# Prologue reordering: weight splitting interleaved with the first LayerNorm and partly moved from the Vector engine to GpSimd

A Trainium2 kernel in raw Bass, reviewed for correctness before it was run.

## The reference

~~~python
import numpy as np
import jax
import jax.numpy as jnp
def _softmax(x, axis=-1):
    return jax.nn.softmax(x, axis=axis)
def _gelu(x):
    return jax.nn.gelu(x, approximate=True)
def _silu(x):
    return jax.nn.silu(x)
def _sigmoid(x):
    return jax.nn.sigmoid(x)
def _layernorm(x, axis=-1, eps=1e-05):
    m = jnp.mean(x, axis=axis, keepdims=True)
    v = jnp.var(x, axis=axis, keepdims=True)
    return (x - m) / jnp.sqrt(v + eps)
def _scatter_add(tgt, idx, src, axis=0):
    return tgt.at[idx].add(src)
def _segment_sum(src, seg, n):
    return jax.ops.segment_sum(src, seg, n)
kernel_name = 'mk_prb_d1_jaxref_r4_01d94d'
def setup_inputs(seed: int=0):
    np.random.seed(seed)
    _w = jnp.asarray
    def _L0_attn_setup():
        import jax, jax.numpy as jnp
        import numpy as np
        B, N, E, H = (2, 512, 256, 8)
        HID = 256
        D = HID // H
        EPS = 1e-08
        def rms_norm(x, scale):
            rms = jnp.linalg.norm(x, axis=-1, keepdims=True) * x.shape[-1] ** (-0.5)
            return scale * (x / (rms + EPS))
        key = jax.random.key(seed)
        ks = jax.random.split(key, 12)
        s = 0.02
        return {'x': jax.random.normal(ks[0], (B, N, E), jnp.float32), 'Wq': jax.random.normal(ks[1], (HID, E), jnp.float32) * s, 'bq': jnp.zeros((HID,), jnp.float32), 'Wk': jax.random.normal(ks[2], (HID, E), jnp.float32) * s, 'bk': jnp.zeros((HID,), jnp.float32), 'Wv': jax.random.normal(ks[3], (HID, E), jnp.float32) * s, 'bv': jnp.zeros((HID,), jnp.float32), 'Wu': jax.random.normal(ks[4], (HID, E), jnp.float32) * s, 'bu': jnp.zeros((HID,), jnp.float32), 'Wo': jax.random.normal(ks[5], (E, HID), jnp.float32) * s, 'bo': jnp.zeros((E,), jnp.float32), 'scale': jnp.ones((HID,), jnp.float32)}
    _L0_attn_in = _L0_attn_setup()
    def _L0_ffn_setup():
        import jax, jax.numpy as jnp
        import numpy as np
        B, T, D, E, H = (8, 512, 256, 8, 64)
        LN_EPS = 1e-05
        key = jax.random.key(seed)
        ks = jax.random.split(key, 4)
        return {'x': jax.random.normal(ks[0], (B, T, D), dtype=jnp.float32), 'Wg': jax.random.normal(ks[1], (E, D), dtype=jnp.float32) * 0.02, 'ln_scale': jnp.ones((E, D), dtype=jnp.float32), 'ln_bias': jnp.zeros((E, D), dtype=jnp.float32), 'W1': jax.random.normal(ks[2], (E, D, H), dtype=jnp.float32) * 0.02, 'b1': jnp.zeros((E, H), dtype=jnp.float32), 'W2': jax.random.normal(ks[3], (E, H, D), dtype=jnp.float32) * 0.02, 'b2': jnp.zeros((E, D), dtype=jnp.float32)}
    _L0_ffn_in = _L0_ffn_setup()
    _d = {'L0_attn_x': _L0_attn_in['x'], 'L0_attn_Wq': _L0_attn_in['Wq'], 'L0_attn_bq': _L0_attn_in['bq'], 'L0_attn_Wk': _L0_attn_in['Wk'], 'L0_attn_bk': _L0_attn_in['bk'], 'L0_attn_Wv': _L0_attn_in['Wv'], 'L0_attn_bv': _L0_attn_in['bv'], 'L0_attn_Wu': _L0_attn_in['Wu'], 'L0_attn_bu': _L0_attn_in['bu'], 'L0_attn_Wo': _L0_attn_in['Wo'], 'L0_attn_bo': _L0_attn_in['bo'], 'L0_attn_scale': _L0_attn_in['scale'], 'L0_ffn_Wg': _L0_ffn_in['Wg'], 'L0_ffn_ln_scale': _L0_ffn_in['ln_scale'], 'L0_ffn_ln_bias': _L0_ffn_in['ln_bias'], 'L0_ffn_W1': _L0_ffn_in['W1'], 'L0_ffn_b1': _L0_ffn_in['b1'], 'L0_ffn_W2': _L0_ffn_in['W2'], 'L0_ffn_b2': _L0_ffn_in['b2']}
    _x0 = _d['L0_attn_x']
    _d['L0_attn_x'] = jax.random.normal(jax.random.fold_in(jax.random.key(seed), 1), (2, 2048, 256), dtype=_x0.dtype)
    del _x0
    return _d
def reference(L0_attn_x, L0_attn_Wq, L0_attn_bq, L0_attn_Wk, L0_attn_bk, L0_attn_Wv, L0_attn_bv, L0_attn_Wu, L0_attn_bu, L0_attn_Wo, L0_attn_bo, L0_attn_scale, L0_ffn_Wg, L0_ffn_ln_scale, L0_ffn_ln_bias, L0_ffn_W1, L0_ffn_b1, L0_ffn_W2, L0_ffn_b2):
    def _L0_attn_ref(x, Wq, bq, Wk, bk, Wv, bv, Wu, bu, Wo, bo, scale):
        import jax, jax.numpy as jnp
        import numpy as np
        B, N, E, H = (2, 512, 256, 8)
        HID = 256
        D = HID // H
        EPS = 1e-08
        def rms_norm(x, scale):
            rms = jnp.linalg.norm(x, axis=-1, keepdims=True) * x.shape[-1] ** (-0.5)
            return scale * (x / (rms + EPS))
        n = x.shape[-2]
        q = x @ Wq.T + bq
        u = x @ Wu.T + bu
        k = x @ Wk.T + bk
        v = x @ Wv.T + bv
        u = jax.nn.silu(u)
        v = jax.nn.silu(v)
        to_heads = lambda t: t.reshape(*t.shape[:-1], H, D).swapaxes(-3, -2)
        q, k, v = map(to_heads, (q, k, v))
        q = jax.nn.elu(q)
        k = jax.nn.elu(k)
        mask = jnp.tril(jnp.ones((n, n), q.dtype))
        energy = jnp.einsum('bhnd,bhmd->bhnm', q, k) * mask
        out = jnp.einsum('bhnm,bhmd->bhnd', energy, v)
        out = out.swapaxes(-3, -2).reshape(*x.shape[:-1], HID)
        out = rms_norm(out, scale)
        out = u * out
        return out @ Wo.T + bo
    def _L0_ffn_ref(x, Wg, ln_scale, ln_bias, W1, b1, W2, b2):
        import jax, jax.numpy as jnp
        import numpy as np
        B, T, D, E, H = (8, 512, 256, 8, 64)
        LN_EPS = 1e-05
        Bs, Ts, Ds = x.shape
        xt = x.reshape(Bs * Ts, Ds)
        logits = xt @ Wg.T
        top1 = jnp.argmax(logits, axis=-1)
        mu = jnp.mean(xt, axis=-1, keepdims=True)
        var = jnp.mean(jnp.square(xt - mu), axis=-1, keepdims=True)
        xhat = (xt - mu) * jax.lax.rsqrt(var + LN_EPS)
        n_experts = Wg.shape[0]
        def body(y, p):
            s_e, b_e, w1, bb1, w2, bb2, eid = p
            h = jax.nn.gelu((xhat * s_e + b_e) @ w1 + bb1, approximate=False)
            out = h @ w2 + bb2
            mask = (top1 == eid)[:, None].astype(out.dtype)
            return (y + mask * out, None)
        y0 = jnp.zeros_like(xt)
        y, _ = jax.lax.scan(body, y0, (ln_scale, ln_bias, W1, b1, W2, b2, jnp.arange(n_experts)))
        return y.reshape(Bs, Ts, Ds)
    x = L0_attn_x
    xn = _layernorm(x, axis=-1)
    x = x + _L0_attn_ref(xn, L0_attn_Wq, L0_attn_bq, L0_attn_Wk, L0_attn_bk, L0_attn_Wv, L0_attn_bv, L0_attn_Wu, L0_attn_bu, L0_attn_Wo, L0_attn_bo, L0_attn_scale) + _L0_ffn_ref(xn, L0_ffn_Wg, L0_ffn_ln_scale, L0_ffn_ln_bias, L0_ffn_W1, L0_ffn_b1, L0_ffn_W2, L0_ffn_b2)
    return x
_drawn_inputs = setup_inputs
def setup_inputs(seed=0):
    import zlib
    import numpy as np
    out = dict(_drawn_inputs(seed))
    spreads = {'L0_attn_bq': (0.0, 0.596),
     'L0_attn_bk': (0.0, 0.1),
     'L0_attn_bv': (0.0, 0.1),
     'L0_attn_bu': (0.0, 0.446),
     'L0_attn_bo': (0.0, 0.1),
     'L0_attn_scale': (1.0, 0.6),
     'L0_ffn_ln_scale': (1.0, 0.6),
     'L0_ffn_ln_bias': (0.0, 2.0),
     'L0_ffn_b1': (0.0, 0.8),
     'L0_ffn_b2': (0.0, 0.1)}
    factors = {}
    for name, (base, spread) in spreads.items():
        noise = np.random.default_rng([zlib.crc32(name.encode()), seed]).standard_normal(out[name].shape)
        drawn = base * np.exp(spread * noise) if base else spread * noise
        out[name] = jnp.asarray(drawn.astype(out[name].dtype))
    for name, factor in factors.items():
        out[name] = (out[name] * factor).astype(out[name].dtype)
    return out
~~~

## The kernel before

This version passed the check below.

Parts that the change does not touch are left out, as marked.

~~~python
import concourse.bass as bass
from concourse import mybir
from contextlib import ExitStack
F32 = mybir.dt.float32
F32R = mybir.dt.float32r
BF16 = mybir.dt.bfloat16
ALU = mybir.AluOpType
ACT = mybir.ActivationFunctionType
AX = mybir.AxisListType
B, T, D = 2, 2048, 256
HEADS, DH = 8, 32
NE, HE = 8, 64
NE_LO = 32
P = 128
CH = 4
NT = CH * P
STEPS = B * T // NT
KT = D // P
HPG = P // DH
MT = NE * HE // P
LN_EPS = 1e-5
RMS_EPS = 1e-8
OFF = -1e30
ENGINES = ("pe", "act", "dve", "pool")
class Counts:
    def __init__(self, me, eng, sems, body=None):
        self.me, self.eng, self.sems, self.body = me, eng, sems, body
        self.count = {n: 0 for n in sems}
        self.start = {n: 0 for n in sems}
        self.marks = {}
        self.i = None
        self.waited = {}
        self.scaled = {}
    def value(self, sem, count):
        if self.i is None:
            return count
        return self.scaled[sem] + (self.start[sem] + count)
    def wait(self, *names, apart=False):
        issued = False
        for name in names:
# ... lines 41 to 43 left out
            if self.me and count > self.waited.get(sem, -10 ** 9):
                self.waited[sem] = count
                if self.i is not None or count > 0:
                    self.eng.wait_ge(self.sems[sem], self.value(sem, count))
                    issued = True
                    if self.me == "sp" and self.i is not None:
                        self.eng.sem_inc(self.apart["sp"], 1)
        if apart and issued and self.me != "sp" and self.i is not None:
            self.eng.sem_inc(self.apart[self.me], 1)
    def op(self, who, issue, after=(), mark=None, apart=False):
        ins = None
        if who == self.me:
            self.wait(*after, apart=apart)
            ins = issue(self.eng)
        if mark:
            if ins is not None:
                ins.then_inc(self.sems[who], 1)
            self.count[who] += 1
            self.marks[mark] = (who, self.count[who])
    def dma(self, who, sem, issue, after=(), n=1):
        if who == self.me:
            self.wait(*after, apart=True)
            for ins in issue(self.eng):
# ... lines 67 to 69 left out
    def loop(self, times, body):
# ... lines 71 to 88 left out
        else:
            body()
            self.found = {"count": dict(self.count), "marks": dict(self.marks)}
            per = self.count
        self.i, self.waited = None, {}
        last = {n: before[n] + (times - 1) * per[n] for n in self.sems}
        self.marks = {name: (sem, count + last[sem]) for name, (sem, count) in self.marks.items()}
        self.count = {n: before[n] + times * per[n] for n in self.sems}
def build(nc, ins, out):
    ctx = ExitStack()
    with ctx:
        def sb(name, shape, dt=F32):
            return ctx.enter_context(nc.sbuf_tensor(name, shape, dt))
        def bank(name):
            return ctx.enter_context(nc.psum_tensor(name, [P, 512], F32))
# ... lines 104 to 110 left out
        expert_off = sb("expert_off", [P, NE, HE], BF16)
        w_hi = sb("w_hi", [P, KT, 4, D], F32R)
        w_lo = sb("w_lo", [P, KT, 4, D], F32R)
        wo_hi = sb("wo_hi", [P, KT, D], F32R)
        wo_lo = sb("wo_lo", [P, KT, D], F32R)
# ... lines 116 to 125 left out
        h_bias = sb("h_bias", [P, MT])
        x_in = [sb(f"x_in{b}", [P, CH, D]) for b in (0, 1)]
        xn = sb("xn", [P, CH, D])
        xn_hi = sb("xn_hi", [P, KT, NT], F32R)
        xn_lo = sb("xn_lo", [P, KT, NT], F32R)
# ... lines 131 to 158 left out
        onehot = sb("onehot", [P, CH, P])
        logit = sb("logit", [P, CH, NE])
        hit = sb("hit", [P, CH, NE])
        top = sb("top", [P, CH])
        win = sb("win", [P, CH])
        ssq = sb("ssq", [P, NT])
        stats = [sb(f"stats{j}", [P, CH, 6]) for j in (0, 1)]
        mv = [sb(f"mv{j}", [P, CH, 2]) for j in (0, 1)]
        eps_var = [sb(f"eps_var{j}", [P, CH]) for j in (0, 1)]
        neg_mean = [sb(f"neg_mean{j}", [P, CH]) for j in (0, 1)]
        rstd = [sb(f"rstd{j}", [P, CH]) for j in (0, 1)]
        shift = [sb(f"shift{j}", [P, CH]) for j in (0, 1)]
        ms = sb("ms", [P, CH])
        rms = sb("rms", [P, CH])
        rinv = sb("rinv", [P, CH])
        w_raw = {"k": energy[0][:, 0, :], "v": energy[0][:, 1, :], "q": energy[1][:, 0, :], "u": energy[1][:, 1, :]}
        w1_raw, w2_raw = x_res[:, :, :].rearrange("p c d -> p (c d)"), g[:, :, :].rearrange("p k n -> p (k n)")
        wo_raw, b2_raw = o[:, 0:KT, :].rearrange("p c d -> p (c d)"), kv_new
        w1_sc, wo_sc = yf[:, :, :], h[0]
        ring = [bank(f"ring{r}") for r in range(3)]
        e_bank = [bank(f"energy_bank{t}") for t in range(KT)]
        o_bank = [bank(f"att_bank{t}") for t in range(KT)]
        kv_bank = bank("kv_bank")
        dma_sems = ["w_k", "w_v", "w_q", "w_u", "w_o", "w_1", "w_2", "w_small", "x_even", "x_odd", "heads",
                    "res", "store"]
        sems = {n: ctx.enter_context(nc.semaphore(f"s_{n}")) for n in list(ENGINES) + dma_sems}
        apart = {n: ctx.enter_context(nc.semaphore(f"s_apart_{n}")) for n in ("dve", "pool", "sp")}
        x_steps = ins["x"].rearrange("b (i c p) d -> i b p c d", c=CH, p=P)
        out_steps = out.rearrange("b (i c p) d -> i b p c d", c=CH, p=P)
        def f32(ap):
            return ap.bitcast(F32)
        def schedule(c):
            op, dma = c.op, c.dma
            turn = [0]
            def next_bank():
                r = turn[0] % len(ring)
                turn[0] += 1
                return ring[r], f"ring{r} free"
            def split(dst_hi, dst_lo, src, after, free, name, who="dve"):
                op("act", lambda e: e.activation(dst_hi, src, ACT.Copy), after=after, mark=f"{name} hi")
                op(who, lambda e: e.tensor_tensor(dst_lo, src, f32(dst_hi), ALU.subtract),
                   after=(f"{name} hi",), mark=f"{name} split")
                if free:
                    c.marks[free] = c.marks[f"{name} split"]
            def load_x(i, b):
                dma("sp", ("x_even", "x_odd")[b], lambda e: [e.dma_start(x_in[b][:, :, :], x_steps[i, b])],
                    after=(f"xh{b} transposed",))
            def norm(b, j, src, dst, src_ready, dst_free, who):
                def stat(e):
                    for k in range(CH):
                        last = e.bn_stats(stats[j][:, k, :], src[:, k, :])
                    return last
                op("dve", stat, after=src_ready, mark=f"stats{j}")
                def aggr(e):
                    for k in range(CH):
                        last = e.bn_aggr(mv[j][:, k, :], stats[j][:, k, :])
                    return last
                op("dve", aggr, after=(f"stats{j}", f"norm{j} scalars"), mark=f"mv{j}", apart=True)
                op("pool", lambda e: e.tensor_scalar(eps_var[j][:, :], mv[j][:, :, 1], LN_EPS, 1.0, ALU.add, ALU.mult),
                   after=(f"mv{j}",), mark=f"eps_var{j}", apart=True)
                op("pool", lambda e: e.tensor_scalar(neg_mean[j][:, :], mv[j][:, :, 0], -1.0, 1.0, ALU.mult, ALU.mult),
                   mark=f"neg_mean{j}")
                op("pool", lambda e: e.tensor_tensor(rstd[j][:, :], eps_var[j][:, :], inv_half_pow[:, :], ALU.pow),
                   after=(f"eps_var{j}",), mark=f"rstd{j}")
                op("pool", lambda e: e.tensor_tensor(shift[j][:, :], neg_mean[j][:, :], rstd[j][:, :], ALU.mult),
                   after=(f"rstd{j}", f"neg_mean{j}"), mark=f"norm{j} scalars")
                def apply(e):
                    for k in range(CH):
                        last = e.tensor_scalar(dst[:, k, :], src[:, k, :], rstd[j][:, k:k + 1], shift[j][:, k:k + 1],
                                               ALU.mult, ALU.add)
                    return last
                op(who, apply, after=(f"norm{j} scalars",) + dst_free, mark=f"norm{j} done", apart=(who == "pool"))
            def norm_x(b, who="pool"):
                norm(b, 0, x_in[b], xn, (("x_even", "x_odd")[b],), ("xn transposed",), who)
            def norm_again(b, who="pool"):
                norm(b, 1, xn, x_in[b], ("norm0 done",), (), who)
                c.marks[f"xh{b} ready"] = c.marks["norm1 done"]
            def transpose_tokens(src, t, name, ready, done=None):
                bk, free = next_bank()
                def go(e):
                    for k in range(CH):
                        last = e.transpose(bk[:, k * P:(k + 1) * P], src[:, k, t * P:(t + 1) * P], ident[:, :])
                    return last
                op("pe", go, after=(ready, free), mark=name)
                return bk, free
            def transpose_xn(t):
                bk, free = transpose_tokens(xn, t, f"xn T{t}", "norm0 done")
                c.marks["xn transposed"] = c.marks[f"xn T{t}"]
                split(xn_hi[:, t, :], xn_lo[:, t, :], bk[:, :], (f"xn T{t}", "projected"), free, f"xnT{t}")
            def transpose_xh(b, t):
                bk, free = transpose_tokens(x_in[b], t, f"xh T{t}", f"xh{b} ready")
                c.marks[f"xh{b} transposed"] = c.marks[f"xh T{t}"]
                split(xh_hi[:, t, :], xh_lo[:, t, :], bk[:, :], (f"xh T{t}", "hidden products"), free, f"xhT{t}")
            def products(bk, passes, first=True, last=True):
                def go(e):
                    for n, (w, x) in enumerate(passes):
                        ins_ = e.matmul(bk, w, x, start=(n == 0), stop=(n == len(passes) - 1))
                    return ins_
                return go
            def three(w_h, w_l, x_h, x_l, tiles):
                out_ = []
                for k in range(tiles):
                    out_ += [(w_h(k), x_h(k)), (w_h(k), x_l(k)), (w_l(k), x_h(k))]
                return out_
            def project(b, what, t, weight=()):
                wi = "kvqu".index(what)
                j = t
                bk, free = next_bank()
                name = f"{what}{t}"
                rows = slice(t * P, (t + 1) * P)
                op("pe", products(bk[:, :], three(lambda k: w_hi[:, k, wi, rows], lambda k: w_lo[:, k, wi, rows],
                                                  lambda k: xn_hi[:, k, :], lambda k: xn_lo[:, k, :], KT)),
                   after=("xnT0 split", "xnT1 split", free) + weight, mark=f"{name} product")
                c.marks["projected"] = c.marks[f"{name} product"]
                op("act", lambda e: e.activation(pre[j][:, :], bk[:, :], ACT.Identity,
                                                 bias=vecs[:, 2 * wi + t:2 * wi + t + 1]),
                   after=(f"{name} product", f"pre{j} used"), mark=f"{name} pre")
                c.marks[free] = c.marks[f"{name} pre"]
                dst = {"k": kT[b], "v": vT, "q": qT[b], "u": uT[b]}[what]
                if what in "kq":
                    op("act", lambda e: e.activation(act_out[j][:, :], pre[j][:, :], ACT.Exp),
                       after=(f"{name} pre",), mark=f"{name} exp")
                    op("dve", lambda e: e.tensor_scalar(pre[j][:, :], pre[j][:, :], -1.0, -1.0, ALU.add, ALU.max),
                       after=(f"{name} exp",), mark=f"{name} linear")
                    op("dve", lambda e: e.scalar_tensor_tensor(dst[:, t, :], act_out[j][:, :], 1.0, pre[j][:, :],
                                                               ALU.min, ALU.add),
                       after=(f"{name} linear",) + ((f"heads",) if what == "q" else ()), mark=f"{name} ready{b}")
                else:
                    op("act", lambda e: e.activation(act_out[j][:, :], pre[j][:, :], ACT.Tanh, scale=0.5),
                       after=(f"{name} pre",), mark=f"{name} tanh")
                    op("dve", lambda e: e.scalar_tensor_tensor(dst[:, t, :], act_out[j][:, :], 1.0, pre[j][:, :],
                                                               ALU.add, ALU.mult),
                       after=(f"{name} tanh",) + (("v in tokens",) if what == "v" else ()), mark=f"{name} ready{b}")
                c.marks[f"pre{j} used"] = c.marks[f"{name} ready{b}"]
            def spread_heads(b, after=()):
# ... lines 294 to 297 left out
            def gate_logits(weight=()):
                bk, free = next_bank()
                op("pe", products(bk[:, :], [(wg[:, k, :], x[:, k, :]) for k in range(KT) for x in (xn_hi, xn_lo)]),
                   after=("xnT0 split", "xnT1 split", free) + weight, mark="logits")
                c.marks["projected"] = c.marks["logits"]
                op("act", lambda e: e.activation(logit_T[:, :], bk[:, :], ACT.Copy),
# ... lines 304 to 331 left out
            def gate_rows(b):
# ... lines 333 to 342 left out
                c.marks[free] = c.marks["on_T"]
            def to_tokens(src, dst, what, half, ready, dst_free):
                bk, free = next_bank()
                def go(e):
                    for k in (0, 1):
                        for t in range(KT):
                            col = k * D + t * P
                            tok = (2 * half + k) * P
                            last = e.transpose(bk[:, col:col + P], src[:, t, tok:tok + P], ident[:, :])
                    return last
                name = f"{what} T{half}"
                op("pe", go, after=ready + (free,), mark=name)
                c.marks[f"{what} in tokens"] = c.marks[name]
                op("act", lambda e: e.activation(dst[:, 2 * half:2 * half + 2, :].rearrange("p c d -> p (c d)"),
                                                 bk[:, :], ACT.Copy), after=(name,) + dst_free,
                   mark=f"{what}_tok{half}")
                c.marks[free] = c.marks[f"{what}_tok{half}"]
            def scores(b, k):
                for t in range(KT):
# ... lines 362 to 369 left out
            def attend(b, k):
# ... lines 371 to 384 left out
                c.marks[f"attended{k % 2}"] = c.marks["att1"]
                def kv(e):
                    for t in range(KT):
                        cols = slice(t * P, (t + 1) * P)
                        last = e.matmul(kv_bank[:, cols], k_tok[:, k, cols], v_tok[:, k, cols],
                                        start=True, stop=True)
                    return last
                op("pe", kv, after=("k_tok0", "k_tok1", "kv masked"), mark="kv")
                op("dve", lambda e: e.tensor_tensor(kv_new[:, :], kv_bank[:, 0:D],
                                                    diag[:, :, :].rearrange("p t n -> p (t n)"), ALU.mult),
                   after=("kv", f"state{b}"), mark="kv masked")
                op("dve", lambda e: e.tensor_tensor(state[b][:, :], state[b][:, :], kv_new[:, :], ALU.add),
                   after=("kv masked", "att1"), mark=f"state{b}")
            def attention_out(b):
                for t in range(KT):
                    op("act", lambda e, t=t: e.activation(sq[:, t, :], o_bank[t][:, :], ACT.Square),
                       after=(f"att{t}", "ya in tokens"), mark=f"sq{t}")
                    op("dve", lambda e, t=t: e.tensor_tensor(g[:, t, :], o_bank[t][:, :], uT[b][:, t, :], ALU.mult),
                       after=(f"sq{t}", f"u{t} ready{b}", f"g{t} split"), mark=f"g{t}")
                    c.marks[f"att{t} read"] = c.marks[f"g{t}"]
                    if t == KT - 1:
                        op("pool", lambda e: e.tensor_tensor(sq[:, 0, :], sq[:, 0, :], sq[:, 1, :], ALU.add),
                           after=("sq0", "sq1"), mark="sq sum")
                    op("dve", lambda e, t=t: e.tensor_copy(g_hi[:, t, :], g[:, t, :]),
                       after=(f"g{t}", "wo products"), mark=f"g{t} hi")
                    op("pool", lambda e, t=t: e.tensor_tensor(g_lo[:, t, :], g[:, t, :], f32(g_hi[:, t, :]),
                                                              ALU.subtract),
                       after=(f"g{t} hi",), mark=f"g{t} split")
            def sum_squares():
                bk, free = next_bank()
# ... lines 415 to 419 left out
            def inverse_rms():
# ... lines 421 to 425 left out
                op("pe", go, after=("ssq", free), mark="ssq in tokens")
                op("dve", lambda e: e.tensor_scalar(ms[:, :], bk[:, :].rearrange("p (c n) -> p c n", c=CH)[:, :, 0], 1.0 / D, None, ALU.mult),
                   after=("ssq in tokens",), mark="ms")
                c.marks[free] = c.marks["ms"]
                op("pool", lambda e: e.tensor_tensor(rms[:, :], ms[:, :], half_pow[:, :], ALU.pow),
                   after=("ms",), mark="rms")
                op("pool", lambda e: e.tensor_scalar(rms[:, :], rms[:, :], RMS_EPS, 1.0, ALU.add, ALU.mult),
                   after=("rms",), mark="rms eps", apart=True)
                op("dve", lambda e: e.reciprocal(rinv[:, :], rms[:, :]), after=("rms eps",), mark="rinv")
            def attention_product(t):
                bk, free = next_bank()
                cols = slice(t * P, (t + 1) * P)
                op("pe", products(bk[:, :], three(lambda k: wo_hi[:, k, cols], lambda k: wo_lo[:, k, cols],
                                                  lambda k: g_hi[:, k, :], lambda k: g_lo[:, k, :], KT)),
                   after=("g0 split", "g1 split", free), mark="wo products")
                op("act", lambda e: e.activation(ya[:, t, :], bk[:, :], ACT.Copy),
                   after=("wo products", "ssq product", "ya in tokens"), mark=f"ya{t}")
                c.marks[free] = c.marks[f"ya{t}"]
            def hidden(b, m):
# ... lines 445 to 447 left out
                op("pe", products(bk[:, :], three(lambda k: w1_hi[:, k, cols], lambda k: w1_lo[:, k, cols],
                                                  lambda k: xh_hi[:, k, :], lambda k: xh_lo[:, k, :], KT)
                                  + [(expert_off[:, 2 * m:2 * m + 2, :].rearrange("p e j -> p (e j)"),
                                      off_T[b][:, :])]),
                   after=("xhT0 split", "xhT1 split", "off_T", free), mark="hidden products")
                op("act", lambda e: e.activation(h[j][:, :], bk[:, :], ACT.Gelu, bias=h_bias[:, m:m + 1]),
                   after=("hidden products", f"h{j} split"), mark=f"h{j}")
                c.marks[free] = c.marks[f"h{j}"]
                op("dve", lambda e: e.tensor_copy(h_hi[:, m, :], h[j][:, :]),
                   after=(f"h{j}", "expert products"), mark=f"h{j} hi")
                op("pool", lambda e: e.tensor_tensor(h_lo[:, m, :], h[j][:, :], f32(h_hi[:, m, :]), ALU.subtract),
                   after=(f"h{j} hi",), mark=f"h{j} split")
            def expert_product(b, t):
                bk, free = next_bank()
                cols = slice(t * P, (t + 1) * P)
                op("pe", products(bk[:, :], [(b2[:, cols], on_T[b][:, :])]
                                  + three(lambda k: w2_hi[:, k, cols], lambda k: w2_lo[:, k, cols],
                                          lambda k: h_hi[:, k, :], lambda k: h_lo[:, k, :], MT)),
                   after=("on_T", "h0 split", "h1 split", free), mark="expert products")
                c.marks[f"expert products{b}"] = c.marks["expert products"]
                op("act", lambda e: e.activation(yf[:, t, :], bk[:, :], ACT.Identity, bias=vecs[:, 8 + t:9 + t]),
# ... lines 469 to 472 left out
            def finish(i, b):
                for half in (0, 1):
                    bk, free = next_bank()
                    def tr(src):
                        def go(e):
                            for k in (0, 1):
                                for t in range(KT):
                                    tok = (2 * half + k) * P
                                    last = e.transpose(bk_[:, k * D + t * P:k * D + (t + 1) * P],
                                                       src[:, t, tok:tok + P], ident[:, :])
                            return last
                        return go
# ... lines 485 to 504 left out
                dma("sp", "store", lambda e: [e.dma_start(out_steps[i, b], o[:, :, :])], after=("o",))
            def tr_at(src, bk, half):
                def go(e):
                    for k in (0, 1):
                        for t in range(KT):
                            tok = (2 * half + k) * P
                            last = e.transpose(bk[:, k * D + t * P:k * D + (t + 1) * P],
                                               src[:, t, tok:tok + P], ident[:, :])
                    return last
                return go
            def constants():
                op("pool", lambda e: e.memset(ident[:, :], 0.0), mark="ident 0")
                op("pool", lambda e: e.affine_select(out=ident[:, :], in_=ident[:, :], compare_op=ALU.not_equal,
                                                     fill=1.0, base=0, pattern=[[-1, P]], channel_multiplier=1),
                   after=("ident 0",), mark="ident")
                op("pool", lambda e: e.memset(causal[:, :, :], 0.5), mark="causal 0")
                op("pool", lambda e: e.affine_select(out=causal[:, :, :], in_=causal[:, :, :], compare_op=ALU.is_ge,
                                                     fill=0.0, base=0, pattern=[[0, HPG], [1, P]],
                                                     channel_multiplier=-1),
                   after=("causal 0",), mark="causal")
                op("pool", lambda e: e.memset(expert_off[:, :, :], OFF), mark="expert_off 0")
                op("pool", lambda e: e.affine_select(out=expert_off[:, :, :], in_=expert_off[:, :, :],
                                                     compare_op=ALU.is_equal, fill=0.0, base=0,
                                                     pattern=[[-1, NE], [0, HE]], channel_multiplier=1),
                   after=("expert_off 0",), mark="expert_off")
                op("pool", lambda e: e.memset(half_pow[:, :], 0.5))
                op("pool", lambda e: e.memset(inv_half_pow[:, :], -0.5), mark="powers")
                def zeros(e):
                    e.memset(diag[:, :, :], 0.0)
                    e.memset(ones[:, :], 1.0)
                    for n in range(NE):
                        e.memset(rank[:, :, n:n + 1], float(NE - n))
                    for b in (0, 1):
                        e.memset(state[b][:, :], 0.0)
                        e.memset(off_T[b][:, :], 0.0)
                        e.memset(f32(on_T[b][:, :]), 0.0)
                    e.memset(f32(wg[:, :, :]), 0.0)
                    e.memset(onehot[:, :, :], 0.0)
                    return e.memset(f32(b2[:, :]), 0.0)
                op("dve", zeros, mark="zeros")
                for b in (0, 1):
                    c.marks[f"state{b}"] = c.marks["zeros"]
                def blocks(e):
                    for n in range(HPG):
                        last = e.memset(diag[DH * n:DH * (n + 1), :, DH * n:DH * (n + 1)], 0.5)
                    return last
                op("dve", blocks, after=("zeros",), mark="diag")
            def load_weights():
                dma("act", "w_small", lambda e: [e.dma_start(cols[:, :], ins["cols"])]
                    + [e.dma_start(b2_raw[row:row + NE, :], ins["b2"]) for row in (0, NE_LO)], n=3)
                load_x(0, 0)
                for wi, what in enumerate("kvqu"):
                    dma("sp", f"w_{what}", lambda e, what=what, wi=wi: [e.dma_start(w_raw[what], ins["w_in"][wi])])
                load_x(0, 1)
                dma("sp", "w_1", lambda e: [e.dma_start(w1_raw, ins["w_1"])])
                dma("sp", "w_2", lambda e: [e.dma_start(w2_raw, ins["w_2"])])
                dma("sp", "w_o", lambda e: [e.dma_start(wo_raw, ins["w_o"])])
            def small_weights():
                op("dve", lambda e: e.tensor_copy(wg[:, :, 0:NE], wg_cols), after=("zeros", "w_small"), mark="wg hi")
                for row in (0, NE_LO):
                    op("dve", lambda e, row=row: e.tensor_copy(b2[row:row + NE, :], b2_raw[row:row + NE, :]),
                       mark="b2 hi")
                op("dve", lambda e: e.tensor_tensor(wg[:, :, NE_LO:NE_LO + NE], wg_cols, f32(wg[:, :, 0:NE]),
                                                    ALU.subtract), after=("wg hi",), mark="wg")
                lo = slice(NE_LO, NE_LO + NE)
                op("dve", lambda e: e.tensor_tensor(b2[lo, :], b2_raw[lo, :], f32(b2[lo, :]), ALU.subtract),
                   after=("b2 hi",), mark="b2")
            def input_weight(what):
                wi = "kvqu".index(what)
                raw = w_raw[what].rearrange("p (k e) -> p k e", k=KT)
                split(w_hi[:, :, wi, :], w_lo[:, :, wi, :], raw, (f"w_{what}",), None, f"W{what}")
            def expert_weights():
                raw1 = w1_raw.rearrange("p (k n) -> p k n", k=KT)
                for k in range(KT):
                    op("pool", lambda e, k=k: e.tensor_tensor(
                        w1_sc[:, k, :].rearrange("p (x j) -> p x j", x=NE),
                        raw1[:, k, :].rearrange("p (x j) -> p x j", x=NE),
                        ln_cols[:, 0, k, :].unsqueeze(2).to_broadcast([P, NE, HE]), ALU.mult),
                       after=("w_small", "w_1"), mark=f"W1{k} scaled")
                    split(w1_hi[:, k, :], w1_lo[:, k, :], w1_sc[:, k, :], (f"W1{k} scaled",), None, f"W1{k}", "pool")
                raw2 = w2_raw.rearrange("p (m d) -> p m d", m=MT)
                split(w2_hi[:, :, :], w2_lo[:, :, :], raw2, ("w_2",), None, "W2", "pool")
                bk, free = next_bank()
                def go(e):
                    for m in range(MT):
                        for k in range(KT):
                            last = e.matmul(bk[:, 2 * m:2 * m + 2], raw1[:, k, m * P:(m + 1) * P],
                                            ln_cols[:, 1, k, 2 * m:2 * m + 2], start=(k == 0), stop=(k == KT - 1))
                    return last
                op("pe", go, after=("w_small", "w_1", free), mark="ln_bias product")
                pairs = bk[:, 0:2 * MT].rearrange("p (m x) -> p m x", x=2)
                for x in (0, 1):
                    rows = slice(HE * x, HE * (x + 1))
                    op("dve", lambda e, x=x, rows=rows: e.tensor_tensor(
                        h_bias[rows, :], pairs[rows, :, x], vecs[rows, 12:16], ALU.add),
                       after=("ln_bias product",), mark="h_bias")
                c.marks[free] = c.marks["h_bias"]
            def output_weight():
                for k in range(KT):
                    op("dve", lambda e, k=k: e.tensor_scalar(wo_sc[:, k * D:(k + 1) * D], wo_raw[:, k * D:(k + 1) * D],
                                                             vecs[:, 10 + k:11 + k], 0.5, ALU.mult, ALU.mult),
                       after=("w_o", "w_small"), mark="Wo scaled")
                split(wo_hi[:, :, :], wo_lo[:, :, :], wo_sc[:, :].rearrange("p (k e) -> p k e", k=KT),
                      ("Wo scaled",), None, "Wo")
            def tick(i, b, project_next=True, norm_next=True):
                n = 1 - b
                turn[0] = 0
                ni = i + b
                units = [(w, t) for w in "kvqu" for t in range(KT)]
                load_residual(i, b)
                if norm_next:
                    load_x(i + 1, b)
                for k in range(CH):
                    scores(b, k)
                    if project_next:
                        for w, t in units[2 * k:2 * k + 2]:
                            project(n, w, t)
                    attend(b, k)
                    if k == 0 and norm_next:
                        norm_x(b)
                    if k == 2 and norm_next:
                        norm_again(b)
                if project_next:
                    gate_logits()
                    spread_heads(n)
                attention_out(b)
                hidden(b, 0)
                hidden(b, 1)
                if norm_next:
                    transpose_xn(0)
                    transpose_xn(1)
                sum_squares()
                hidden(b, 2)
                hidden(b, 3)
                if project_next:
                    choose_expert()
                attention_product(0)
                attention_product(1)
                inverse_rms()
                if project_next:
                    for half in (0, 1):
                        to_tokens(kT[n], k_tok, "k", half, (f"k0 ready{n}", f"k1 ready{n}"), ("kv",))
                    for half in (0, 1):
                        to_tokens(vT, v_tok, "v", half, (f"v0 ready{n}", f"v1 ready{n}"), ("kv",))
                    transpose_xh(n, 0)
                    transpose_xh(n, 1)
                expert_product(b, 0)
                expert_product(b, 1)
                if project_next:
                    gate_rows(n)
                finish(i, b)
            c.op("act", lambda e: e.preload_act_table(ACT.Exp))
            constants()
            load_weights()
            norm_x(0, "dve")
            norm_again(0, "dve")
            small_weights()
            op("pool", lambda e: e.memset(q_heads[:, :, :, :], 0.0), mark="q_heads 0")
            for what in "kv":
                input_weight(what)
            transpose_xn(0)
            transpose_xn(1)
            for what in "qu":
                input_weight(what)
            for w in "kvqu":
                for t in range(KT):
                    project(0, w, t, (f"W{w} split",))
                if w == "k":
                    norm_x(1)
            gate_logits(("wg",))
            spread_heads(0, ("q_heads 0",))
            norm_again(1)
            transpose_xh(0, 0)
            transpose_xh(0, 1)
            choose_expert()
            expert_weights()
            output_weight()
            transpose_xn(0)
            transpose_xn(1)
            for half in (0, 1):
                to_tokens(kT[0], k_tok, "k", half, ("k0 ready0", "k1 ready0"), ())
            for half in (0, 1):
                to_tokens(vT, v_tok, "v", half, ("v0 ready0", "v1 ready0"), ())
            gate_rows(0)
            pairs = STEPS // 2
            def body():
                tick(c.i if c.i is not None else 0, 0)
                tick(c.i if c.i is not None else 0, 1)
            c.loop(pairs - 1, body)
            tick(pairs - 1, 0, norm_next=False)
            tick(pairs - 1, 1, project_next=False, norm_next=False)
            if c.me == "sp":
                c.wait("store")
        dry = Counts(None, None, sems)
        schedule(dry)
        body = dry.found
        walks = {}
        for me in list(ENGINES) + ["sp"]:
            walks[me] = body
        uses = list(sems)
        block = ctx.enter_context(nc.Block())
        def run(me, eng):
            c = Counts(me, eng, sems, body)
            c.uses = uses
            c.apart = apart
            schedule(c)
        @block.tensor
        def _(eng):
            run("pe", eng)
        @block.scalar
        def _(eng):
# ... lines 716 to 720 left out
        def _(eng):
            run("pool", eng)
        @block.sync
        def _(eng):
            run("sp", eng)
def kernel(**inputs):
# ... lines 727 to 745 left out
    for name, value in laid.items():
        arrays[f"in_{name}"] = np.ascontiguousarray(value)
        ins[name] = nc.dram_tensor(f"in_{name}", value.shape, mybir.dt.from_np(value.dtype),
                                   kind="ExternalInput").ap()
    out = nc.dram_tensor("out", (B, T, D), F32, kind="ExternalOutput").ap()
# ... lines 751 to 754 left out
~~~

## The change

The change shortens the kernel's start-up. The high/low split of the K weight is placed in the gap where the Vector engine waits for GpSimd to compute the first norm's scalars, through a `meanwhile` hook in `norm`. The first transposes follow directly, and the V, Q and U weight residuals are computed on GpSimd, so the Vector engine is free for `norm_again(0)` and the small weights. The first projections can then start sooner, with the loop body unchanged.

~~~diff
--- before.py
+++ after.py
@@ -202,9 +202,9 @@
                     c.marks[free] = c.marks[f"{name} split"]
             def load_x(i, b):
                 dma("sp", ("x_even", "x_odd")[b], lambda e: [e.dma_start(x_in[b][:, :, :], x_steps[i, b])],
                     after=(f"xh{b} transposed",))
-            def norm(b, j, src, dst, src_ready, dst_free, who):
+            def norm(b, j, src, dst, src_ready, dst_free, who, meanwhile=lambda: None):
                 def stat(e):
                     for k in range(CH):
                         last = e.bn_stats(stats[j][:, k, :], src[:, k, :])
                     return last
@@ -221,16 +221,17 @@
                 op("pool", lambda e: e.tensor_tensor(rstd[j][:, :], eps_var[j][:, :], inv_half_pow[:, :], ALU.pow),
                    after=(f"eps_var{j}",), mark=f"rstd{j}")
                 op("pool", lambda e: e.tensor_tensor(shift[j][:, :], neg_mean[j][:, :], rstd[j][:, :], ALU.mult),
                    after=(f"rstd{j}", f"neg_mean{j}"), mark=f"norm{j} scalars")
+                meanwhile()
                 def apply(e):
                     for k in range(CH):
                         last = e.tensor_scalar(dst[:, k, :], src[:, k, :], rstd[j][:, k:k + 1], shift[j][:, k:k + 1],
                                                ALU.mult, ALU.add)
                     return last
                 op(who, apply, after=(f"norm{j} scalars",) + dst_free, mark=f"norm{j} done", apart=(who == "pool"))
-            def norm_x(b, who="pool"):
-                norm(b, 0, x_in[b], xn, (("x_even", "x_odd")[b],), ("xn transposed",), who)
+            def norm_x(b, who="pool", **meanwhile):
+                norm(b, 0, x_in[b], xn, (("x_even", "x_odd")[b],), ("xn transposed",), who, **meanwhile)
             def norm_again(b, who="pool"):
                 norm(b, 1, xn, x_in[b], ("norm0 done",), (), who)
                 c.marks[f"xh{b} ready"] = c.marks["norm1 done"]
             def transpose_tokens(src, t, name, ready, done=None):
@@ -568,12 +569,12 @@
                                                     ALU.subtract), after=("wg hi",), mark="wg")
                 lo = slice(NE_LO, NE_LO + NE)
                 op("dve", lambda e: e.tensor_tensor(b2[lo, :], b2_raw[lo, :], f32(b2[lo, :]), ALU.subtract),
                    after=("b2 hi",), mark="b2")
-            def input_weight(what):
+            def input_weight(what, who="dve"):
                 wi = "kvqu".index(what)
                 raw = w_raw[what].rearrange("p (k e) -> p k e", k=KT)
-                split(w_hi[:, :, wi, :], w_lo[:, :, wi, :], raw, (f"w_{what}",), None, f"W{what}")
+                split(w_hi[:, :, wi, :], w_lo[:, :, wi, :], raw, (f"w_{what}",), None, f"W{what}", who)
             def expert_weights():
                 raw1 = w1_raw.rearrange("p (k n) -> p k n", k=KT)
                 for k in range(KT):
                     op("pool", lambda e, k=k: e.tensor_tensor(
@@ -655,18 +656,16 @@
                 finish(i, b)
             c.op("act", lambda e: e.preload_act_table(ACT.Exp))
             constants()
             load_weights()
-            norm_x(0, "dve")
+            norm_x(0, "dve", meanwhile=lambda: input_weight("k"))
+            transpose_xn(0)
+            transpose_xn(1)
+            for what in "vqu":
+                input_weight(what, "pool")
             norm_again(0, "dve")
             small_weights()
             op("pool", lambda e: e.memset(q_heads[:, :, :, :], 0.0), mark="q_heads 0")
-            for what in "kv":
-                input_weight(what)
-            transpose_xn(0)
-            transpose_xn(1)
-            for what in "qu":
-                input_weight(what)
             for w in "kvqu":
                 for t in range(KT):
                     project(0, w, t, (f"W{w} split",))
                 if w == "k":
~~~

## The check

The check is the build for the chip, then a run in the instruction-level simulator with its race detector on. The run must end, and the outputs must be finite and agree with the reference within bounds. The ways it can end:

A. it passes
B. a data race: two accesses to the same memory (SBUF, PSUM or DRAM) that nothing orders, a PSUM bank conflict among them
C. a semaphore race: a wait that different increments can meet, or an increment or clear that is not ordered with a wait and can change what the wait sees
D. deadlock or hang: instructions wait on each other for ever, whether the build finds the cycle, the simulator stops, or the run times out
E. NaN or inf turns up in an output or on the way
F. wrong values: finite, but they differ from the reference by more than the check allows
G. a read of memory that was never written or still holds another tile's data, or an access out of bounds
H. the build refuses the kernel: no space, an operand or instruction that the hardware rules do not allow, or a check of the builder such as low-precision accumulation
I. the chip stops the program with an error

## The review, before the run

**Python plumbing.** `norm_x(..., **meanwhile)` forwards the hook to `norm`. `input_weight` is already defined when `schedule` calls the lambda. Every walker, the dry one included, calls the hook at the same place, so mark counts agree across engines. Safe.

**Engine orders after the change, up to the first projection.**
- ACT: `w_small` DMAs, Wk hi, xnT0 hi, xnT1 hi, Wv/Wq/Wu hi, then k0 pre.
- DVE: zeros, diag, stats0, mv0, Wk split, norm0 apply, xnT0 split, xnT1 split, stats1, mv1, norm1 apply, small weights.
- Pool: constants, norm0 scalars, Wv/Wq/Wu split, norm1 scalars, `q_heads` memset.

Every wait points to work that can finish without the waiter. No cycle.

**w_hi / w_lo.** ACT writes hi, and DVE or Pool writes lo after `f"{name} hi"`. PE reads after `f"W{w} split"`, which now names Pool for v, q and u. Pool already does this F32R subtract for W1 and W2, so the operand forms are proven.

**w_raw in `energy`.** Pool now reads v, q and u there. The first energy writes need scores, which follow the PE projections that waited on those Pool splits. Ordered.

**xn.** `norm_x(1)` overwrites `xn` from Pool. Its scalars wait for the second `mv0`, which lies behind norm1 apply in DVE's count. The transposes are covered by "xn transposed". Safe.

**ident.** PE waits for norm0 done. DVE reached that after Pool's norm0 scalars, which come after `ident`. Safe.

**PSUM ring.** `next_bank()` is called in the same order: xn T0, xn T1, k0, k1 use ring0, ring1, ring2, ring0. Each reuse waits on the same free mark as before. Safe.

**Loop.** DVE's prologue count falls by three and Pool's rises by three. All moves lie before `project(0, ...)`, so the part of the prologue from there to the loop keeps its order.

**cols / vecs: least trust.** `cols` is written by the DMA `e.dma_start(cols[:, :], ins["cols"])` on semaphore `w_small`, issued from ACT. `output_weight` reads `vecs` under "w_small", and no other weight DMA could supply those columns, so `vecs` is a view of `cols`.

`project` reads it as `bias=vecs[:, 2 * wi + t:2 * wi + t + 1]`. Its only waits are `after=(f"{name} product", f"pre{j} used")`, with no `w_small`.

Before the change the order was transitive. DVE ran `small_weights`, whose first copy has `after=("zeros", "w_small")`, before the Wk split. PE waited for "Wk split" at a DVE count beyond that copy, and ACT waited for PE.

Now Wk split runs inside `norm_x(0)`, and both xnT splits also precede `small_weights` on DVE. Following k0 pre backwards:
- ACT waits for the k0 product.
- PE waited for xnT0 split, xnT1 split and Wk split, all at DVE counts below "wg hi". ring2 and `pre0 used` carry no mark yet.
- DVE had by then waited on x_even, Pool's norm0 scalars and ACT's hi copies.
- ACT itself waited on w_k, w_v, w_q, w_u and PE, never on w_small. Pool had not waited on it by then either.

So no path leads from the completion of the `cols` DMA to the bias reads of k0 and k1. Issuing that DMA from ACT does not help. The Trainium skill's page "DMA: Bandwidth & Descriptors" says data is known to have landed only once the completion semaphore reaches its full count.

From v0 on, `pre0 used` is the DVE mark "k0 ready0", which lies after `small_weights`, so later projections are ordered. Two activations are exposed.

In simulated time the small DMA, issued first, very likely lands long before k0 pre. Values would then be right and nothing would be read unwritten. A detector that judges by ordering should still report the DMA write against the ACT read.

**Numerics.** The same subtraction runs on another engine. No concern.

Chances: A 8%, B 86%, C 1%, D 1%, E 0.5%, F 1%, G 1.5%, H 0.5%, I 0.5%.

Forecast: B

## The result

The version failed with a data race.

~~~text
RaceCondition: Single-core race (core 0)
READ(cols) without proper synchronization with prior op WRITE(cols) that updates s_w_small to 16, but this READ only waited on s_w_small >= 0. The prior op is SDMA packets on HWDGE queue of Activation (qActDynamicHW) engines 0,1,2,3,4,5,6,7,8,9,10,11,12,13,14,15 (#0 on engine 0).
Prior Instruction I-1421 : ACT DMACopy out=[dt.float32@cols_set:[[64, 128], [1, 64]]] in=[dt.float32@in_cols_set:[[64, 128], [1, 64]]] queue=qActDynamicHW mode=Copy oob_is_err=True cce_op=AluOpType.bypass single_packet=False ant_dge_precooked=True  update:S[s_w_small]+=16
Current Instruction I-1437 : ACT Activation wait:S[s_pe]>=3 out=[dt.float32@pre0_set:[[512, 128], [1, 512]]] in=[dt.float32@ring2_set:[[512, 128], [1, 512]], dt.float32@cols_set:[[64, 128], [1, 1]], 1, 0] func=ActivationFunctionType.Identity  update:S[s_act]++1
~~~

## The repair

A later version passed the same check. Against the failing version:

~~~diff
--- before.py
+++ after.py
@@ -267,19 +267,19 @@
                 bk, free = next_bank()
                 name = f"{what}{t}"
                 rows = slice(t * P, (t + 1) * P)
                 op("pe", products(bk[:, :], three(lambda k: w_hi[:, k, wi, rows], lambda k: w_lo[:, k, wi, rows],
                                                   lambda k: xn_hi[:, k, :], lambda k: xn_lo[:, k, :], KT)),
                    after=("xnT0 split", "xnT1 split", free) + weight, mark=f"{name} product")
                 c.marks["projected"] = c.marks[f"{name} product"]
                 op("act", lambda e: e.activation(pre[j][:, :], bk[:, :], ACT.Identity,
                                                  bias=vecs[:, 2 * wi + t:2 * wi + t + 1]),
-                   after=(f"{name} product", f"pre{j} used"), mark=f"{name} pre")
+                   after=(f"{name} product", f"pre{j} used") + weight, mark=f"{name} pre")
                 c.marks[free] = c.marks[f"{name} pre"]
                 dst = {"k": kT[b], "v": vT, "q": qT[b], "u": uT[b]}[what]
                 if what in "kq":
                     op("act", lambda e: e.activation(act_out[j][:, :], pre[j][:, :], ACT.Exp),
                        after=(f"{name} pre",), mark=f"{name} exp")
                     op("dve", lambda e: e.tensor_scalar(pre[j][:, :], pre[j][:, :], -1.0, -1.0, ALU.add, ALU.max),
                        after=(f"{name} exp",), mark=f"{name} linear")
                     op("dve", lambda e: e.scalar_tensor_tensor(dst[:, t, :], act_out[j][:, :], 1.0, pre[j][:, :],
                                                                ALU.min, ALU.add),
@@ -661,19 +661,19 @@
             transpose_xn(0)
             transpose_xn(1)
             for what in "vqu":
                 input_weight(what, "pool")
             norm_again(0, "dve")
             small_weights()
             op("pool", lambda e: e.memset(q_heads[:, :, :, :], 0.0), mark="q_heads 0")
             for w in "kvqu":
                 for t in range(KT):
-                    project(0, w, t, (f"W{w} split",))
+                    project(0, w, t, (f"W{w} split", "w_small"))
                 if w == "k":
                     norm_x(1)
             gate_logits(("wg",))
             spread_heads(0, ("q_heads 0",))
             norm_again(1)
             transpose_xh(0, 0)
             transpose_xh(0, 1)
             choose_expert()
             expert_weights()
~~~

## Which parts matter

Each of these was run through the same check:

- only the part of the repair at lines 276 to 276 (from `after=(f"{name} product", f"pre{j} used"), mark=f"{name} pre")`) of the failing version: failed with a data race, as before
- only the part of the repair at lines 670 to 670 (from `project(0, w, t, (f"W{w} split",))`) of the failing version: passed the check

## Why

**The fault.** `project` reads a bias column of `cols` on ACT: `bias=vecs[:, 2 * wi + t:2 * wi + t + 1]`. The tool's message confirms that this operand lies in `cols_set`. The column arrives by `e.dma_start(cols[:, :], ins["cols"])`, whose completion is counted on `w_small`. In the failing version this activation's only waits are `after=(f"{name} product", f"pre{j} used")`, and neither names that semaphore.

**Why the version before passed.** The order was borrowed from DVE. `small_weights` begins with a copy that has `after=("zeros", "w_small")`. In DVE's program order it stood before `input_weight("k")` and before both xnT splits. PE waited for those DVE counts, and ACT waited for PE. So the arrival of `cols` was implied only through the chain DVE, PE, ACT.

**What the change did.** It put the Wk split inside `norm_x(0)` through `meanwhile`, and moved `transpose_xn(0)` and `transpose_xn(1)` ahead of `small_weights`. All three DVE marks that the k0 product waits on now have counts below "wg hi". None of the waits that k0 pre depends on, directly or through another engine, reaches `w_small`.

**How the message arises.** PE's first three marks are xn T0 (1), xn T1 (2) and the k0 product (3). The ring hands out ring0, ring1 and ring2 in that order. The reported Activation waits on `S[s_pe]>=3`, reads `ring2` and writes `pre0`, so it is k0 pre. The tool finds that it "only waited on s_w_small >= 0", while the DMA of `cols` raises the semaphore to 16. By the code, k1 pre has the same gap. The run stopped at the first report and does not show it.

**Which repair line cures it.** The change to `project(0, w, t, (f"W{w} split", "w_small"))` passes alone. `weight` is already part of the PE product's `after`, so PE now waits for `w_small` before the k0 product. ACT waits for that product, so the bias read follows the landed data. This adds a real semaphore wait and is a cure. Three DMAs share `w_small`; the wait amount sits in code left out, but the pass shows that it orders the read.

**Which does not.** Adding `+ weight` to the ACT op alone still fails with a data race. There, for k0 and k1, `weight` is only "Wk split", whose DVE count precedes `small_weights`. With the call-site change it makes ACT's dependence direct, but it is neither sufficient nor needed. In the loop `weight` is empty, so nothing changes there.

**Not settled.** Adding "w_small" to the ACT op alone in the prologue's calls, without making PE wait, should also order the read (not run). The evidence does not show how close in time the DMA and the read were.

## On a chip

The fault is real on a chip: issuing the DMA from ACT does not make ACT wait for it, and the skill page "DMA: Bandwidth & Descriptors" says that data is known to have landed only at the full semaphore count. If the transfer were late, the first K projections could use whatever `cols` held before and give wrong values without an error. Since the DMA is issued early, it would probably land in time in most runs; no timing is shown.

## The review in hindsight

The review was right in letter and place. The deciding step was to take a read with no wait of its own, ask how it had been ordered before, and find the carrier: DVE ran `small_weights` ahead of the Wk split. It then checked each DVE mark that the k0 product still waits on and found all of them "at DVE counts below "wg hi"".

Its reading of `vecs` as a view of `cols` was an inference from `output_weight`, and the tool's operand list confirms it. Its claim that k1 is exposed too follows from the code, but the run does not show it. No real flaw appears in the part that decided the forecast.

## What to carry to other kernels

When a change reorders one engine's instructions, list the waits that move later or to another engine, and look for reads elsewhere that leaned on them transitively. Give a read of DMA-loaded data a chain of waits back to that DMA's completion semaphore; issuing the DMA earlier on the same engine is not such a chain. An added wait helps if it names the missing semaphore or a mark that itself lies behind a wait on it: here waiting on "Wk split" from ACT still failed, while naming "w_small" in the wait of the PE product passed.
